# A change to a kernel

A Trainium2 kernel in raw Bass. Each change is traced through the code before it is run; then its result is given, and at the end why.

## The inputs

From the reference program:

~~~python
kernel_name = 'mk_xattn_ffn_d1_seqx_r8_6cf414'
~~~

The reference program's inputs, by name, type and shape:

~~~text
x: float32 [2, 512, 128]
ctx_1024: float32 [2, 77, 128]
L0_xattn_Wq: float32 [128, 128]
L0_xattn_bq: float32 [128]
L0_xattn_Wk: float32 [128, 128]
L0_xattn_bk: float32 [128]
L0_xattn_Wv: float32 [128, 128]
L0_xattn_bv: float32 [128]
L0_ffn_gate_w: float32 [128, 8]
L0_ffn_gate_b: float32 [8]
L0_ffn_w1: float32 [8, 128, 512]
L0_ffn_b1: float32 [8, 512]
L0_ffn_w2: float32 [8, 512, 128]
L0_ffn_b2: float32 [8, 128]
~~~

## The kernel

This version passes the check below. Parts that the changes do not touch are left out, as marked.

~~~python
from contextlib import ExitStack
import concourse.bass as bass
from concourse import mybir
F32 = mybir.dt.float32
BF16 = mybir.dt.bfloat16
F16 = mybir.dt.float16
U32 = mybir.dt.uint32
I32 = mybir.dt.int32
ALU = mybir.AluOpType
ACT = mybir.ActivationFunctionType
AX_X = mybir.AxisListType.X
P = 128
EPS = 1e-5
LOG_TINY = -87.33654
BIG = 4096.0
def xattn_moe_kernel(nc, x, ctx_in, Wq, bq, Wk, bk, Wv, bv, gate_w, gate_b, w1, b1, w2, b2, out):
    B, SQ, D = x.shape
    SKV = ctx_in.shape[1]
    E, _, H = w1.shape
    N = B * SQ
    I = SQ // P
    T = B * I
    S = E - 1
    J = S + T
    C = H // P
    SCALE = 1.0 / float(D) ** 0.5
    EXT = D + E
    ROW = EXT + 2
    RING = 8
    LOG_I, LOG_T, LOG_SQ = (n.bit_length() - 1 for n in (I, T, SQ))
    assert D == P and H == C * P and SKV <= P and B == 2 and E == 8 and T == S + 1
    assert (I, T, SQ) == (1 << LOG_I, 1 << LOG_T, 1 << LOG_SQ)
    rows_dram = nc.dram_tensor("token_rows", [N, ROW], F32).ap()
    with ExitStack() as ctx:
        def sb(name, shape, dt=F32):
            return ctx.enter_context(nc.sbuf_tensor(name, shape, dt))
        def sem(name):
            return ctx.enter_context(nc.semaphore(name))
        bank = [ctx.enter_context(nc.psum_tensor(f"bank{i}", [P, 512], F32)) for i in range(8)]
# ... lines 40 to 51 left out
        before = sb("before", [P, P], BF16)
        ones_bf = sb("ones_bf", [P, P], BF16)
# ... lines 54 to 60 stand in the diff
        token = sb("token", [P, T])
        minus_e = sb("minus_e", [P, E + 1])
# ... lines 63 to 70 left out
        xn, xT = sb("xn", [P, B, I, D]), sb("xT", [P, B, I, P])
        p_sb, pn_sb = sb("p_sb", [P, B, I, SKV]), sb("pn_sb", [P, B, I, SKV])
# ... lines 73 to 80 stand in the diff
        gap, second, pick = sb("gap", [P, T]), sb("second", [P, T]), sb("pick", [P, T])
        first_best, weight, weighted = (sb(n, [P, T]) for n in ("first_best", "weight", "weighted"))
        esum, inv_esum = sb("esum", [P, T]), sb("inv_esum", [P, T])
        r3, f3 = sb("r3", [P, T, E]), sb("f3", [P, T, E])
        chosen = sb("chosen", [P, T + 1, E], BF16)
        ntile, first = sb("ntile", [P, E + 1]), sb("first", [P, E + 1])
        cmp8, cmpj = sb("cmp8", [P, E, T]), sb("cmpj", [1, T, E])
        expert_f = sb("expert_f", [1, T])
        table = sb("table", [1, T + 1], I32)
        rtok, lo, hi = sb("rtok", [P, T], I32), sb("lo", [P, T], I32), sb("hi", [P, T], I32)
# ... lines 91 to 108 stand in the diff
        xb2 = sb("xb2", [P, 2, D])
        y_sb = sb("y_sb", [P, J, D])
        x_loaded = [sem(f"x_loaded{b}") for b in range(B)]
        ctx_loaded, wq_loaded, wk_loaded, wv_loaded = (sem(n) for n in (
            "ctx_loaded", "wq_loaded", "wk_loaded", "wv_loaded"))
        bk_loaded, gate_loaded, experts_loaded, b1_loaded = (sem(n) for n in (
# ... lines 115 to 119 left out
        pool_chain, dve_chain = sem("pool_chain"), sem("dve_chain")
        ident_ready, consts_ready, centre_ready, ones_bf_ready, bv_pad_ready, warm_ready = (sem(n) for n in (
# ... lines 122 to 124 left out
        ctxT_ready, wqT_ready, kT_ready, gwc_ready, score_w_ready, vT_ready, v_ready = (sem(n) for n in (
            "ctxT_ready", "wqT_ready", "kT_ready", "gwc_ready", "score_w_ready", "vT_ready", "v_ready"))
        var_ready, rstd_ready, bv_wide_loaded = sem("var_ready"), sem("rstd_ready"), sem("bv_wide_loaded")
        xn_ready, xT_ps, xT_ready = sem("xn_ready"), sem("xT_ps"), sem("xT_ready")
        s_ps, max_ready, p_ready, pT_ps, pT_ready = (sem(n) for n in (
            "s_ps", "max_ready", "p_ready", "pT_ps", "pT_ready"))
# ... lines 131 to 145 stand in the diff
        xs_ready, xsT_ps, xsT_ready, y_ps, y_ready, y_stored = (sem(n) for n in (
            "xs_ready", "xsT_ps", "xsT_ready", "y_ps", "y_ready", "y_stored"))
        xb2_ready = sem("xb2_ready")
# ... lines 149 to 155 stand in the diff
        def s_tile(b, i, n=SKV + E):
            return s_bank[b][:, i * (SKV + E):i * (SKV + E) + n]
        def x1_tile(b, i):
            return bank[4 + 2 * b + i // 2][:, (i % 2) * EXT:(i % 2 + 1) * EXT]
# ... lines 160 to 163 left out
        def w2_of(j, e, c):
            return w2_sb[:, j + 1, c, :] if j < S else w2_sb[:, bass.ds(e, 1), c, :].rearrange("p a d -> p (a d)")
        def b1_of(j, e, c):
            return b1T[:, j + 1, c:c + 1] if j < S else b1T[:, bass.ds(e, 1), c:c + 1].rearrange("p a c -> p (a c)")
        def b2_of(j, e):
            return b2_wide[:, j + 1, :] if j < S else b2_wide[:, bass.ds(e, 1), :].rearrange("p a d -> p (a d)")
        xsT_bank = [bank[6], bank[0]]
# ... lines 171 to 183 stand in the diff
            sp.dma_start(x_sb[:, 0, :, 0:D], x_dram[0]).then_inc(x_loaded[0], 16)
            sp.dma_start(x_sb[:, 1, :, 0:D], x_dram[1]).then_inc(x_loaded[1], 16)
            sp.dma_start(bk_sb[:, :], bk.rearrange("(d a) -> d a", a=1)).then_inc(bk_loaded, 16)
            sp.dma_start(bq_sb[:, :], bq.rearrange("(d a) -> d a", a=1)).then_inc(bq_loaded, 16)
            sp.dma_start(gw_sb[:, :], gate_w).then_inc(gw_loaded, 16)
            sp.dma_start(bv_col[:, :], bv.rearrange("(d a) -> d a", a=1)).then_inc(bv_col_loaded, 16)
            sp.dma_start(bv_wide[:, 0:D], bv.rearrange("(a d) -> a d", a=1).to_broadcast([SKV, D])).then_inc(bv_wide_loaded, 16)
            sp.dma_start(gb_sb[:, :], gate_b.rearrange("(a e) -> a e", a=1).to_broadcast([P, E])).then_inc(gate_loaded, 16)
            sp.dma_start(b1_sb[:, :], b1.rearrange("e (c q) -> (e c) q", q=P)).then_inc(b1_loaded, 16)
            for lo_e, hi_e in ((1, E // 2), (E // 2, E)):
                sp.dma_start(w1_sb[:, lo_e:hi_e], w1[lo_e:hi_e].rearrange("e d h -> d e h")).then_inc(experts_loaded, 16)
                for e in range(lo_e, hi_e):
# ... lines 196 to 207 stand in the diff
            tiles = sp.value_load(table[0:1, T:T + 1], min_val=T, max_val=J)
            def copy_w1(k):
                e = sp.value_load(table[0:1, k:k + 1], min_val=0, max_val=E - 1)
                sp.dma_start(w1_more[:, k, :], w1_sb[:, bass.ds(e, 1), :].rearrange("p a h -> p (a h)")).then_inc(
                    w1_copied[k], 16)
            sp.wait_ge(experts_loaded, 16 * (2 + S))
            sp.wait_ge(expert0_loaded, 32)
# ... lines 215 to 226 left out
        def _(pool):
            made = [0]
            def step(ins):
                made[0] += 1
                ins.then_inc(pool_chain, 1)
# ... lines 232 to 234 left out
            pool.affine_select(out=ident[:, :], in_=ident[:, :], compare_op=ALU.not_equal, fill=1.0, base=0,
                               pattern=[[-1, P]], channel_multiplier=1).then_inc(ident_ready, 1)
            step(pool.memset(centre[:, :], -1.0 / D))
            pool.wait_ge(pool_chain, made[0])
            pool.affine_select(out=centre[:, :], in_=centre[:, :], compare_op=ALU.not_equal, fill=1.0 - 1.0 / D, base=0,
                               pattern=[[-1, P]], channel_multiplier=1).then_inc(centre_ready, 1)
# ... lines 241 to 246 left out
            def inverse_root(src, dst, b, at):
                pool.wait_ge(var_ready, at)
# ... lines 249 to 252 left out
            pool.affine_select(out=before[:, :], in_=before[:, :], compare_op=ALU.is_gt, fill=0.0, base=0,
                               pattern=[[1, P]], channel_multiplier=-1)
# ... lines 255 to 279 stand in the diff
            def scatter(j):
                pool.wait_ge(y_ready, j + 1)
# ... lines 282 to 290 stand in the diff
            pool.wait_ge(dst_ready, 1)
            def gather_ahead(j):
                if landed(j) > 16:
                    pool.wait_ge(gathered[j % RING], landed(j) - 16)
# ... lines 295 to 308 left out
        def _(act):
# ... lines 310 to 342 left out
            act.activation(vT[:, :, :], bank[2][:, 0:B * SKV].rearrange("p (b s) -> p b s", b=B), ACT.Identity,
                           bias=bv_col[:, 0:1]).then_inc(vT_ready, 1)
# ... lines 345 to 354 left out
            evict_pairs(1, pT, pT_bank, SKV, pT_ps, pT_ready)
            for k in range(2 * B):
# ... lines 357 to 377 stand in the diff
            def relu_half(j):
                e = expert_of(act, j)
                act.wait_ge(act_h_ps, j + 1)
# ... lines 381 to 398 stand in the diff
                    copy_xsT(1)
                elif j + 1 < T:
                    copy_xsT(j + 1)
                    relu_half(j)
                elif j + 1 < J:
                    with act.If(tiles <= j + 1):
                        relu_half(j)
                    with act.Else():
                        copy_xsT(j + 1)
                        relu_half(j)
                        step_and_next(j + 1)
# ... lines 410 to 417 stand in the diff
            def step(ins):
                made[0] += 1
                ins.then_inc(dve_chain, 1)
                return made[0]
            def settled(at=None):
                dve.wait_ge(dve_chain, made[0] if at is None else at)
            def over_e(a, n=E):
                return a.unsqueeze(2).to_broadcast([a.shape[0], a.shape[1], n])
            def over_t(a, n=T):
                return a.unsqueeze(1).to_broadcast([a.shape[0], n, a.shape[1]])
            def variance(src, b, stats, mv, varp):
                for i in range(I):
                    last = step(dve.bn_stats(stats[:, b * I + i, :], src(i)))
# ... lines 431 to 474 left out
            def first_stats(k):
                t = 2 * k
                dve.wait_ge(x1_ps, k + 1)
                dve.bn_stats(stats2[:, t, :], x1_tile(t // I, t % I)[:, 0:D])
            def second_stats(k):
                t = 2 * k + 1
                dve.bn_stats(stats2[:, t, :], x1_tile(t // I, t % I)[:, 0:D]).then_inc(stats_ready, 1)
# ... lines 482 to 493 stand in the diff
                means_at = pair_mean(k)
            first_stats(2)
# ... lines 496 to 503 left out
            def normalized_logits(b):
                dve.wait_ge(x1_ready, 2 * (b + 1))
                dve.wait_ge(rstd_ready, B + b + 1)
                ts = slice(b * I, (b + 1) * I)
                return step(dve.tensor_tensor(zr[:, ts, :], rows[:, b, :, D:EXT], over_e(rstd2[:, ts], E), ALU.mult))
            def logits(b, zr_at):
                ts = slice(b * I, (b + 1) * I)
                settled(zr_at)
                return step(dve.tensor_tensor(z[:, ts, :], zr[:, ts, :], over_t(gb_sb[:, :], I), ALU.add))
            def best_of(b, z_at):
                settled(z_at)
                return [step(dve.max(top[:, t, :], z[:, t, :])) for t in range(b * I, (b + 1) * I)]
# ... lines 516 to 531 stand in the diff
            indices(I - 1, best_at[I - 1])
# ... lines 533 to 536 left out
            dve.tensor_tensor(zd[:, :, :], top[:, :, :], over_e(top[:, :, 0], 8), ALU.subtract).then_inc(zd_ready, 1)
            settled()
            step(dve.scalar_tensor_tensor(out=second[:, :], in0=gap[:, :], scalar=LOG_TINY, in1=top_at[:, :, 1],
                                          op0=ALU.is_gt, op1=ALU.mult))
            settled()
            dve.tensor_tensor(pick[:, :], second[:, :], top_at[:, :, 0], ALU.max).then_inc(pick_ready, 1)
# ... lines 543 to 549 stand in the diff
            settled(first_at)
            dve.tensor_tensor(weight[:, :], first_best[:, :], ez[:, :, 1], ALU.max).then_inc(weight_ready, 1)
            settled(esum_at)
            dve.reciprocal(inv_esum[:, :], esum[:, :]).then_inc(esum_ready, 1)
# ... lines 554 to 633 stand in the diff
                dve.wait_ge(dve_h_ps, j + 1)
                for c in range(HALF, C):
                    dve.tensor_scalar(hT[:, j % 2, c], dve_h_bank[j % 2][:, (c - HALF) * P:(c - HALF + 1) * P],
                                      b1_of(j, e, c), 0.0, ALU.add, ALU.max).then_inc(dve_h_ready, 1)
            def add_b2(j):
# ... lines 639 to 662 stand in the diff
                    add_residual(0)
                elif j + 1 < T:
                    scale_rows(j + 1)
                    add_b2(j - 1)
                    add_residual(j - 2)
                    relu_half(j)
                elif j + 1 < J:
                    with dve.If(tiles <= j + 1):
                        finish(j)
                    with dve.Else():
                        scale_rows(j + 1)
                        add_b2(j - 1)
                        add_residual(j - 2)
                        relu_half(j)
                        step_and_next(j + 1)
                else:
                    finish(j)
            def finish(j):
# ... lines 681 to 683 left out
                add_b2(j)
# ... lines 685 to 694 stand in the diff
                for _ in range(n):
                    pe.matmul(to[:, 0:P], ones_bf[:, :], ones_bf[:, :], start=True, stop=True)
# ... lines 697 to 700 left out
            for b in range(B):
                ins = pe.transpose(bank[0][:, b * SKV:(b + 1) * SKV], ctx_sb[:, b, :], ident[0:SKV, 0:SKV])
# ... lines 703 to 780 left out
            rank = bank[2][:, 0:(T + 1) * E]
            pe.matmul(rank, ones_bf[0:1, :], skip0[:, :, :].rearrange("a t e -> a (t e)"), start=True, stop=False,
                      skip_group_check=True)
            for t in range(T):
                pe.matmul(rank[:, (t + 1) * E:], ones_bf[:, :],
                          chosen[:, t, :].unsqueeze(1).to_broadcast([P, T - t, E]),
                          start=False, stop=False, skip_group_check=True)
# ... lines 788 to 810 stand in the diff
                    pe.wait_ge(w1_copied[j - S], 16)
                pe.wait_ge(xsT_ready, j + 1)
                for c in range(C):
                    to, at, done = ((act_h_bank, c, act_h_ps) if c < HALF else (dve_h_bank, c - HALF, dve_h_ps))
# ... lines 815 to 849 stand in the diff
                elif j + 1 < T:
                    layer1(j)
                    turn_x(j + 1)
                    layer2(j - 1)
                elif j + 1 < J:
                    layer1(j)
                    with pe.If(tiles <= j + 1):
                        layer2(j - 1)
                        layer2(j)
                    with pe.Else():
                        turn_x(j + 1)
                        layer2(j - 1)
                        step_and_next(j + 1)
                else:
                    layer1(j)
# ... lines 865 to 874 stand in the diff
    import numpy as _np
# ... lines 876 to 889 left out
~~~

## The check

Each version is built for the chip and then run in the instruction-level simulator with its race detector on. The run must end, and the outputs must be finite and agree with the reference within bounds. A version can fail by a data race, a semaphore race, a deadlock, NaN or inf, wrong values, a read of memory that it has not written, or a refusal by the build. The simulator fills memory that was never written with NaN and refuses most reads of bytes that still belong to an earlier tile. The race detector takes semaphore waits and drains, with what follows from them, as order. Queue order serves between TensorE's matmuls and transposes, except in the row-tile case below; on another engine it does not order a compute instruction's write after an earlier compute instruction's read, whatever the distance. It also counts as data races, when nothing orders them, two engines on one PSUM bank and 32-partition quadrant, reads included; two matmuls from different row tiles of one tiling mode into one bank and quadrant; and two Pool instructions in which different Q7 cores both read or both write the same 16 partitions, the cores being counted from each operand's start partition. A wait on an engine's compute instruction covers its earlier compute instructions. Most reads of SBUF or PSUM bytes last written under another tensor's name are refused, padding included.

## Change 1, to the kernel above

~~~diff
--- before.py
+++ after.py
@@ -54,7 +54,7 @@
         half = sb("half", [P, I])
         lo_iota = sb("lo_iota", [P, P], F16)
         e_iota = sb("e_iota", [P, E])
-        j_iota = sb("j_iota", [P, J])
+        j_iota = sb("j_iota", [P, T])
         j_less_e = sb("j_less_e", [1, T, E])
         thr = sb("thr", [P, T])
         skip0 = sb("skip0", [1, T + 1, E], BF16)
@@ -73,8 +73,7 @@
         nsmax, ssum, sinv = (sb(n, [P, B, I]) for n in ("nsmax", "ssum", "sinv"))
         pT = sb("pT", [SKV, B, I, P])
         rows = sb("rows", [P, B, I, ROW])
-        stats2, mv2, varp2, rstd2 = (sb("stats2", [P, T, 6]), sb("mv2", [P, T, 2]), sb("varp2", [P, T]),
-                                     sb("rstd2", [P, T]))
+        stats2, varp2, rstd2 = sb("stats2", [P, T, 6]), sb("varp2", [P, T]), sb("rstd2", [P, T])
         zr = sb("zr", [P, T, E])
         z, zd, ez = sb("z", [P, T, E]), sb("zd", [P, T, E]), sb("ez", [P, T, E])
         top, top_at = sb("top", [P, T, 8]), sb("top_at", [P, T, 8], U32)
@@ -91,18 +90,17 @@
         ftok, tile_of = sb("ftok", [P, T]), sb("tile_of", [P, T])
         own_tile, from_own = sb("own_tile", [P, T]), sb("from_own", [P, T])
         moved = sb("moved", [P, T])
-        lo_f, away = sb("lo_f", [P, T]), sb("away", [P, T, P], F16)
-        hit = sb("hit", [P, T, 2, J], F16)
+        chosen_token, own_token = sb("chosen_token", [P, T, S], F16), sb("own_token", [P, T, S], F16)
+        own, own_scale = sb("own", [P, T, S]), sb("own_scale", [P, T, 3, S], BF16)
+        hit, hit_token = sb("hit", [P, T, T]), sb("hit_token", [P, T, T], F16)
+        hit_scale = sb("hit_scale", [P, T, 3, T], BF16)
+        scale, scale_part, scale_rest = sb("scale", [P, T]), sb("scale_part", [P, T, 3], BF16), sb("scale_rest", [P, T])
+        slot_scale = sb("slot_scale", [P, J])
         lo_hot = sb("lo_hot", [P, T, P], F16)
         src_row, dst_row = sb("src_row", [P, J], U32), sb("dst_row", [P, J], U32)
-        emptyv = sb("emptyv", [P, J])
-        row_int, part_p, part_b, part_i, part_pb = (sb(n, [P, J], I32) for n in ("row_int", "part_p", "part_b", "part_i", "part_pb"))
-        part_ie = sb("part_ie", [P, J])
+        empty = sb("empty", [P, J])
         b2_wide = sb("b2_wide", [P, E, D])
-        neg_mean, own_scale = sb("neg_mean", [P, T]), sb("own_scale", [P, T])
-        centred = sb("centred", [P, T, D])
-        first_hot = sb("first_hot", [P, T, P])
-        own_mask, home_hot = sb("own_mask", [P, T]), sb("home_hot", [P, T, P])
+        home_hot = sb("home_hot", [P, T, P])
         gat = sb("gat", [P, J, ROW])
         xs, xsT = sb("xs", [P, 2, D]), sb("xsT", [P, 2, P])
         hT = sb("hT", [P, 2, C, P])
@@ -131,15 +129,18 @@
         pn_ready, x1_ps, stats_ready = sem("pn_ready"), sem("x1_ps"), sem("stats_ready")
         xg_ready, x1_ready, zd_ready, ez_ready = (sem(n) for n in ("xg_ready", "x1_ready", "zd_ready", "ez_ready"))
         pick_ready, weight_ready, esum_ready = sem("pick_ready"), sem("weight_ready"), sem("esum_ready")
-        lo_f_ready, away_ready, act_hot_ready = sem("lo_f_ready"), sem("away_ready"), sem("act_hot_ready")
-        lo_ready, pool_hot_ready, means_ready = sem("lo_ready"), sem("pool_hot_ready"), sem("means_ready")
-        chosen_ready, rank_ps, hot_ready, slot_ps = (sem(n) for n in (
-            "chosen_ready", "rank_ps", "hot_ready", "slot_ps"))
-        rows_ready, rows_stored = sem("rows_ready"), sem("rows_stored")
+        lo_ready, dve_hot_ready, pool_hot_ready = sem("lo_ready"), sem("dve_hot_ready"), sem("pool_hot_ready")
+        chosen_ready, rank_ps, chosen_token_ready, scale_ready, parts_ready = (sem(n) for n in (
+            "chosen_ready", "rank_ps", "chosen_token_ready", "scale_ready", "parts_ready"))
+        rows_stored = sem("rows_stored")
+        own_token_ready, own_ps, own_scale_ready, own_scale_ps = (sem(n) for n in (
+            "own_token_ready", "own_ps", "own_scale_ready", "own_scale_ps"))
+        hit_token_ready, late_ps, hit_scale_ready, late_scale_ps = (sem(n) for n in (
+            "hit_token_ready", "late_ps", "hit_scale_ready", "late_scale_ps"))
         src_ready, dst_ready, table_ready = sem("src_ready"), sem("dst_ready"), sem("table_ready")
-        neg_mean_ready, centred_ready, own_scale_ready = sem("neg_mean_ready"), sem("centred_ready"), sem("own_scale_ready")
-        act_first_ready, dve_first_ready = sem("act_first_ready"), sem("dve_first_ready")
-        own_mask_ready, act_home_ready, dve_home_ready = sem("own_mask_ready"), sem("act_home_ready"), sem("dve_home_ready")
+        late_src_ready = sem("late_src_ready")
+        own_ready, act_home_ready, dve_home_ready, home_ps = (sem(n) for n in (
+            "own_ready", "act_home_ready", "dve_home_ready", "home_ps"))
         gathered = [sem(f"gathered{k}") for k in range(RING)]
         w1_copied = [sem(f"w1_copied{k}") for k in range(T)]
         late_stored = [sem(f"late_stored{j}") for j in range(T, J)]
@@ -149,7 +150,7 @@
         act_h_ps, act_h_ready, dve_h_ps, dve_h_ready = (sem(n) for n in (
             "act_h_ps", "act_h_ready", "dve_h_ps", "dve_h_ready"))
         x_dram = x.rearrange("b (p i) d -> b p i d", i=I)
-        rows_store = rows_dram.rearrange("(p t) c -> p t c", t=T)
+        rows_store = rows_dram.rearrange("(b p i) c -> b p (i c)", b=B, i=I)
         out_dram = out.rearrange("b s d -> (b s) d")
         s_bank = [bank[0], bank[1]]
         pT_bank, xT_bank = [[bank[2], bank[0]], [bank[3], bank[1]]], [[bank[6], bank[7]], [bank[4], bank[5]]]
@@ -171,13 +172,14 @@
         act_h_bank, dve_h_bank = [bank[4], bank[2]], [bank[5], bank[3]]
         y_bank = [bank[7], bank[1]]
         HALF = C // 2
-        POOL_HOT, ACT_HOT = 3, 2
-        GATHERED_FIRST = list(range(1, RING))
+        POOL_HOT = 1
         def landed(j):
             return 16 * (j // RING + (1 if j % RING else 0))
-        ACT_FIRST, DVE_FIRST, FIRST_ORDER = (3, 4, 1, 2), (0, 5, 6, 7), (3, 0, 4, 1, 5, 2, 6, 7)
-        ACT_HOME, DVE_HOME, HOME_ORDER, HOME_EARLY = (0, 1, 2, 3), (4, 5, 6, 7), (0, 1, 4, 2, 5, 3, 6, 7), 3
-        WARM_START, WARM_CTX, WARM_WQ, WARM_ROUTER, WARM_RANK = 28, 9, 5, 80, 44
+        ACT_HOME, DVE_HOME, HOME_ORDER = (0, 1, 2, 3, 4, 5), (6, 7), (0, 1, 6, 2, 7, 3, 4, 5)
+        home_bank = bank[7][:, 0:EXT + 1]
+        own_slot, own_slot_scale = bank[3][:, 0:S], bank[6][:, 0:3 * S].rearrange("p (k j) -> p k j", k=3)
+        late_slot, late_slot_scale = bank[1][:, 0:T], bank[1][:, T:4 * T].rearrange("p (k j) -> p k j", k=3)
+        WARM_START, WARM_CTX, WARM_WQ, WARM_ROUTER, WARM_RANK, WARM_OWN, WARM_HOME = 28, 9, 5, 80, 28, 6, 8
         block = ctx.enter_context(nc.Block())
         @block.sync
         def _(sp):
@@ -196,12 +198,7 @@
                     sp.dma_start(w2_sb[:, e], w2[e].rearrange("(c p) d -> p c d", p=P)).then_inc(experts_loaded, 16)
             sp.dma_start(b2_wide[:, :, :], b2.rearrange("e d -> (e d)").rearrange("(a f) -> a f", a=1)
                          .to_broadcast([P, E * D])).then_inc(b2_loaded, 16)
-            for b in range(B):
-                sp.wait_ge(x1_ready, 2 * (b + 1))
-                sp.dma_start(rows_store[:, b * I:(b + 1) * I, 0:EXT], rows[:, b, :, 0:EXT]).then_inc(rows_stored, 16)
-            sp.wait_ge(means_ready, B)
-            sp.wait_ge(rows_ready, 1)
-            sp.dma_start(rows_store[:, :, EXT:], rows[:, :, :, EXT:].rearrange("p b i c -> p (b i) c")).then_inc(rows_stored, 16)
+            sp.wait_ge(rows_stored, 16 * B)
             sp.dma_start(w1_sb[:, 0], w1[0]).then_inc(expert0_loaded, 16)
             sp.dma_start(w2_sb[:, 0], w2[0].rearrange("(c p) d -> p c d", p=P)).then_inc(expert0_loaded, 16)
             sp.wait_ge(table_ready, 1)
@@ -255,25 +252,35 @@
             pool.memset(minus_e[:, :], -1.0)
             pool.memset(ntile[:, 0:1], 0.0)
             pool.memset(chosen[:, T, :], 0.0)
-            for tensor, pattern, base, scale in ((lo_iota, [[1, P]], 0, 0), (e_iota, [[1, E]], 0, 0), (j_iota, [[1, J]], 0, 0),
-                                                 (j_less_e, [[1, T], [-1, E]], S - 1, 0), (thr, [[P, T]], P, 0),
-                                                 (token, [[1, T]], 0, T)):
-                at = tensor[:, :, :] if tensor is j_less_e else tensor[:, :]
-                last = pool.iota(at, pattern=pattern, base=base, channel_multiplier=scale,
+            for tensor, pattern, base, step_p in ((lo_iota, [[1, P]], 0, 0), (e_iota, [[1, E]], 0, 0), (j_iota, [[1, T]], S, 0),
+                                                  (j_less_e, [[1, T], [-1, E]], S - 1, 0), (thr, [[P, T]], P, 0),
+                                                  (token, [[SQ, B], [1, I]], 1, I)):
+                at = (tensor[:, :, :] if tensor is j_less_e else
+                      tensor[:, :].rearrange("p (b i) -> p b i", b=B) if tensor is token else tensor[:, :])
+                last = pool.iota(at, pattern=pattern, base=base, channel_multiplier=step_p,
                                  allow_small_or_imprecise_dtypes=True)
             last.then_inc(consts_ready, 1)
             for b in range(B):
                 inverse_root(varp2, rstd2, b, B + b + 1)
+            pool.wait_ge(chosen_ready, 1)
+            pool.tensor_tensor(chosen_token[:, :, :], chosen[:, 0:T, 1:], token[:, :].unsqueeze(2).to_broadcast([P, T, S]),
+                               ALU.mult).then_inc(chosen_token_ready, 1)
             pool.wait_ge(weight_ready, 1)
             step(pool.tensor_tensor(weighted[:, :], weight[:, :], rstd2[:, :], ALU.mult))
             pool.wait_ge(pool_chain, made[0])
             pool.wait_ge(esum_ready, 1)
-            pool.tensor_tensor(rows[:, :, :, EXT + 1], weighted[:, :].rearrange("p (b i) -> p b i", b=B),
-                               inv_esum[:, :].rearrange("p (b i) -> p b i", b=B), ALU.mult).then_inc(rows_ready, 1)
+            pool.tensor_tensor(scale[:, :], weighted[:, :], inv_esum[:, :], ALU.mult).then_inc(scale_ready, 1)
+            pool.wait_ge(scale_ready, 1)
+            step(pool.tensor_copy(scale_part[:, :, 0], scale[:, :]))
             pool.wait_ge(lo_ready, 1)
             for t in range(T - POOL_HOT, T):
                 ins = pool.tensor_scalar(lo_hot[:, t, :], lo_iota[:, :], lo[:, t:t + 1], None, ALU.is_equal)
             ins.then_inc(pool_hot_ready, 1)
+            pool.wait_ge(pool_chain, made[0])
+            step(pool.tensor_tensor(scale_part[:, :, 1], scale[:, :], scale_part[:, :, 0], ALU.subtract))
+            step(pool.tensor_tensor(scale_rest[:, :], scale[:, :], scale_part[:, :, 0], ALU.subtract))
+            pool.wait_ge(pool_chain, made[0])
+            pool.tensor_tensor(scale_part[:, :, 2], scale_rest[:, :], scale_part[:, :, 1], ALU.subtract).then_inc(parts_ready, 1)
             def gather(j):
                 pool.indirect_dma_start(gat[:, j, :], None, rows_dram,
                                         bass.IndirectOffsetOnAxis(src_row[:, j:j + 1], 0)).then_inc(gathered[j % RING], 16)
@@ -282,9 +289,12 @@
                 pool.indirect_dma_start(out_dram, bass.IndirectOffsetOnAxis(dst_row[:, j:j + 1], 0), y_sb[:, j, :], None,
                                         bounds_check=N - 1, oob_is_err=False).then_inc(
                                             y_stored if j < T else late_stored[j - T], 16)
-            pool.wait_ge(rows_stored, 16 * (B + 1))
+            pool.wait_ge(rows_stored, 16 * B)
             pool.wait_ge(src_ready, 1)
-            for j in GATHERED_FIRST:
+            for j in range(1, S):
+                gather(j)
+            pool.wait_ge(late_src_ready, 1)
+            for j in range(S, RING):
                 gather(j)
             pool.wait_ge(table_ready, 1)
             tiles = pool.value_load(table[0:1, T:T + 1], min_val=T, max_val=J)
@@ -357,21 +367,12 @@
                 act.wait_ge(stats_ready, k + 1)
                 act.copy(rows[:, k // 2, k % 2 * 2:k % 2 * 2 + 2, 0:EXT],
                          bank[4 + k][:, 0:2 * EXT].rearrange("p (i d) -> p i d", i=2)).then_inc(x1_ready, 1)
-            act.wait_ge(neg_mean_ready, 1)
-            for t in range(T):
-                act.wait_ge(x1_ready, t // 2 + 1)
-                act.activation(centred[:, t, :], rows[:, t // I, t % I, 0:D], ACT.Identity,
-                               bias=neg_mean[:, t:t + 1]).then_inc(centred_ready, 1)
+            for b in range(B):
+                act.wait_ge(x1_ready, 2 * (b + 1))
+                act.wait_ge(var_ready, B + b + 1)
+                act.dma_start(rows_store[b], rows[:, b].rearrange("p i c -> p (i c)")).then_inc(rows_stored, 16)
             act.wait_ge(zd_ready, 1)
             act.activation(ez[:, :, :], zd[:, :, :], ACT.Exp).then_inc(ez_ready, 1)
-            act.wait_ge(consts_ready, 1)
-            act.wait_ge(lo_f_ready, 1)
-            mine = range(T - POOL_HOT - ACT_HOT, T - POOL_HOT)
-            for t in mine:
-                act.activation(away[:, t, :], lo_iota[:, :], ACT.Abs, bias=lo_f[:, t:t + 1], scale=-1.0).then_inc(away_ready, 1)
-            for k, t in enumerate(mine):
-                act.wait_ge(away_ready, k + 1)
-                act.activation(lo_hot[:, t, :], away[:, t, :], ACT.Relu, bias=1.0, scale=-1.0).then_inc(act_hot_ready, 1)
             def copy_xsT(j):
                 act.wait_ge(xsT_ps, j + 1)
                 act.copy(xsT[:, j % 2], xsT_bank[j % 2][:, 0:P]).then_inc(xsT_ready, 1)
@@ -381,18 +382,11 @@
                 for c in range(HALF):
                     act.activation(hT[:, j % 2, c], act_h_bank[j % 2][:, c * P:(c + 1) * P], ACT.Relu,
                                    bias=b1_of(j, e, c)).then_inc(act_h_ready, 1)
-            act.wait_ge(own_scale_ready, 1)
-            act.wait_ge(act_hot_ready, ACT_HOT)
-            for t in ACT_FIRST:
-                if t not in mine:
-                    act.wait_ge(hot_ready, 1)
-                act.mul(first_hot[:, t, :], lo_hot[:, t, :], own_scale[:, t:t + 1]).then_inc(act_first_ready, 1)
-            act.wait_ge(own_mask_ready, 1)
+            act.wait_ge(own_ready, 1)
+            act.wait_ge(dve_hot_ready, 1)
             act.wait_ge(pool_hot_ready, 1)
             for t in ACT_HOME:
-                act.mul(home_hot[:, t, :], lo_hot[:, t, :], own_mask[:, t:t + 1]).then_inc(act_home_ready, 1)
-            act.wait_ge(table_ready, 1)
-            tiles = act.value_load(table[0:1, T:T + 1], min_val=T, max_val=J)
+                act.mul(home_hot[:, t, :], lo_hot[:, t, :], own[:, t, 0:1]).then_inc(act_home_ready, 1)
             def step_and_next(j):
                 if j == 0:
                     relu_half(0)
@@ -410,8 +404,11 @@
                 else:
                     relu_half(j)
             copy_xsT(0)
-            for j in range(T):
+            for j in range(S):
                 step_and_next(j)
+            act.wait_ge(table_ready, 1)
+            tiles = act.value_load(table[0:1, T:T + 1], min_val=T, max_val=J)
+            step_and_next(S)
         @block.vector
         def _(dve):
             made = [0]
@@ -482,12 +479,12 @@
             def pair_mean(k):
                 dve.wait_ge(stats_ready, k + 1)
                 for t in (2 * k, 2 * k + 1):
-                    at = step(dve.bn_aggr(mv2[:, t, :], stats2[:, t, :]))
+                    at = step(dve.bn_aggr(rows[:, t // I, t % I, EXT:], stats2[:, t, :]))
                 return at
             def batch_variance(b, means_at):
                 settled(means_at)
                 ts = slice(b * I, (b + 1) * I)
-                dve.tensor_scalar(varp2[:, ts], mv2[:, ts, 1], EPS, None, ALU.add).then_inc(var_ready, 1)
+                dve.tensor_scalar(varp2[:, ts], rows[:, b, :, EXT + 1], EPS, None, ALU.add).then_inc(var_ready, 1)
             for k in range(2):
                 first_stats(k)
                 second_stats(k)
@@ -516,16 +513,11 @@
             def indices(t, top_ready_at):
                 settled(top_ready_at)
                 return step(dve.max_index(top_at[:, t, :], top[:, t, :], z[:, t, :]))
-            def keep_means(b):
-                dve.tensor_copy(rows[:, b, :, EXT], mv2[:, b * I:(b + 1) * I, 0]).then_inc(means_ready, 1)
             zr_at = normalized_logits(0)
-            dve.tensor_scalar(neg_mean[:, :], mv2[:, :, 0], -1.0, None, ALU.mult).then_inc(neg_mean_ready, 1)
             z_at = logits(0, zr_at)
-            keep_means(0)
             best_at = best_of(0, z_at)
             for i in range(I - 2):
                 indices(i, best_at[i])
-            keep_means(1)
             zr_at = normalized_logits(1)
             indices(I - 2, best_at[I - 2])
             z_at = logits(1, zr_at)
@@ -543,7 +535,6 @@
             dve.wait_ge(pick_ready, 1)
             dve.tensor_tensor(chosen[:, 0:T, :], over_t(e_iota[:, :]), over_e(pick[:, :]),
                               ALU.is_equal).then_inc(chosen_ready, 1)
-            step(dve.tensor_scalar(own_tile[:, :], pick[:, :], -1.0, None, ALU.add))
             first_at = step(dve.tensor_tensor(first_best[:, :], second[:, :], top_at[:, :, 0], ALU.is_le))
             dve.wait_ge(ez_ready, 1)
             esum_at = step(dve.tensor_reduce(esum[:, :], ez[:, :, :], AX_X, ALU.add))
@@ -554,80 +545,86 @@
             rank = bank[2][:, 0:(T + 1) * E].rearrange("p (t e) -> p t e", e=E)
             dve.wait_ge(rank_ps, 1)
             step(dve.tensor_tensor(r3[:, :, :], rank[:, 0:T, :], chosen[:, 0:T, :], ALU.mult))
-            step(dve.tensor_tensor(cmp8[:, :, :], over_e(rank[:, T, :], T), over_t(thr[:, :], E), ALU.is_gt))
-            settled(made[0] - 1)
+            settled()
             with nc.allow_low_precision("ranks are whole numbers below 2**24"):
-                step(dve.tensor_reduce(rtok[:, :], r3[:, :, :], AX_X, ALU.add))
-            settled(made[0] - 1)
-            step(dve.tensor_reduce(ntile[:, 1:], cmp8[:, :, :], AX_X, ALU.add))
-            settled(made[0] - 1)
+                rtok_at = step(dve.tensor_reduce(rtok[:, :], r3[:, :, :], AX_X, ALU.add))
+            settled(rtok_at)
             dve.tensor_single_scalar(lo[:, :], rtok[:, :], P - 1, ALU.bitwise_and).then_inc(lo_ready, 1)
+            dve.wait_ge(chosen_token_ready, 1)
+            dve.scalar_tensor_tensor(out=own_token[:, :, :], in0=over_e(rtok[:, :], S), scalar=float(P), in1=chosen_token[:, :, :],
+                                     op0=ALU.is_lt, op1=ALU.mult).then_inc(own_token_ready, 1)
+            dve.wait_ge(lo_ready, 1)
+            for t in range(T - POOL_HOT):
+                ins = dve.tensor_scalar(lo_hot[:, t, :], lo_iota[:, :], lo[:, t:t + 1], None, ALU.is_equal)
+            ins.then_inc(dve_hot_ready, 1)
+            dve.scalar_tensor_tensor(out=own[:, :, :], in0=over_e(rtok[:, :], S), scalar=float(P), in1=chosen[:, 0:T, 1:],
+                                     op0=ALU.is_lt, op1=ALU.mult).then_inc(own_ready, 1)
+            dve.wait_ge(own_ps, 1)
+            dve.tensor_scalar(src_row[:, 0:S], own_slot, -1.0, 0.0, ALU.add, ALU.max).then_inc(src_ready, 1)
+            dve.wait_ge(parts_ready, 1)
+            dve.wait_ge(own_ready, 1)
+            dve.tensor_tensor(own_scale[:, :, :, :], own[:, :, :].unsqueeze(2).to_broadcast([P, T, 3, S]),
+                              scale_part[:, :, :].unsqueeze(3).to_broadcast([P, T, 3, S]), ALU.mult).then_inc(own_scale_ready, 1)
+            empty_at = step(dve.tensor_scalar(empty[:, 0:S], own_slot, 0.0, BIG, ALU.is_equal, ALU.mult))
+            settled(empty_at)
+            step(dve.scalar_tensor_tensor(out=dst_row[:, 0:S], in0=own_slot, scalar=-1.0, in1=empty[:, 0:S],
+                                          op0=ALU.add, op1=ALU.add))
+            dve.wait_ge(dve_hot_ready, 1)
+            dve.wait_ge(pool_hot_ready, 1)
+            for t in DVE_HOME:
+                dve.tensor_scalar(home_hot[:, t, :], lo_hot[:, t, :], own[:, t, 0:1], None, ALU.mult).then_inc(dve_home_ready, 1)
+            cmp_at = step(dve.tensor_tensor(cmp8[:, :, :], over_e(rank[:, T, :], T), over_t(thr[:, :], E), ALU.is_gt))
             hi_at = step(dve.tensor_single_scalar(hi[:, :], rtok[:, :], P.bit_length() - 1, ALU.arith_shift_right))
-            settled(made[0] - 1)
+            own_tile_at = step(dve.tensor_scalar(own_tile[:, :], pick[:, :], -1.0, None, ALU.add))
+            settled(cmp_at)
+            ntile_at = step(dve.tensor_reduce(ntile[:, 1:], cmp8[:, :, :], AX_X, ALU.add))
+            settled(own_tile_at)
+            from_at = step(dve.tensor_tensor(from_own[:, :], own_tile[:, :], hi[:, :], ALU.add))
+            settled(ntile_at)
             first_at = step(dve.tensor_tensor_scan(first[:, :], minus_e[:, :], ntile[:, :], float(E), ALU.add, ALU.add))
-            settled(hi_at)
-            dve.wait_ge(lo_ready, 1)
-            dve.tensor_copy(lo_f[:, :], lo[:, :]).then_inc(lo_f_ready, 1)
-            step(dve.tensor_tensor(from_own[:, :], own_tile[:, :], hi[:, :], ALU.add))
+            dve.wait_ge(own_scale_ps, 1)
+            own_sum_at = step(dve.tensor_reduce(slot_scale[:, 0:S], own_slot_scale.rearrange("p k j -> p j k"), AX_X, ALU.add))
             settled(first_at)
             f3_at = step(dve.tensor_tensor(f3[:, :, :], chosen[:, 0:T, :], over_t(first[:, 0:E]), ALU.mult))
-            settled(hi_at)
-            dve.wait_ge(lo_ready, 1)
-            for t in range(T - POOL_HOT - ACT_HOT):
-                if t == 1:
-                    settled(f3_at)
-                    ftok_at = step(dve.tensor_reduce(ftok[:, :], f3[:, :, :], AX_X, ALU.add))
-                if t == 2:
-                    settled(ftok_at)
-                    moved_at = step(dve.scalar_tensor_tensor(out=moved[:, :], in0=hi[:, :], scalar=0.0, in1=ftok[:, :],
-                                                             op0=ALU.is_gt, op1=ALU.mult))
-                step(dve.tensor_scalar(lo_hot[:, t, :], lo_iota[:, :], lo[:, t:t + 1], None, ALU.is_equal))
-            settled(moved_at)
-            tile_at = step(dve.tensor_tensor(tile_of[:, :], from_own[:, :], moved[:, :], ALU.add))
-            settled(tile_at)
-            step(dve.tensor_tensor(hit[:, :, 1, :], over_e(tile_of[:, :], J), over_t(j_iota[:, :]), ALU.is_equal))
-            dve.wait_ge(rows_ready, 1)
-            dve.scalar_tensor_tensor(out=own_scale[:, :], in0=tile_of[:, :], scalar=0.0,
-                                     in1=rows[:, :, :, EXT + 1].rearrange("p b i -> p (b i)"),
-                                     op0=ALU.is_equal, op1=ALU.mult).then_inc(own_scale_ready, 1)
-            settled()
-            dve.tensor_tensor(hit[:, :, 0, :], hit[:, :, 1, :], over_e(token[:, :], J), ALU.mult).then_inc(hot_ready, 1)
-            cmpj_at = step(dve.tensor_tensor(cmpj[:, :, :], over_t(first[0:1, 1:]), j_less_e[:, :, :], ALU.is_le))
-            dve.tensor_scalar(own_mask[:, :], tile_of[:, :], 0.0, None, ALU.is_equal).then_inc(own_mask_ready, 1)
-            def scale_one_hot(t):
-                dve.tensor_scalar(first_hot[:, t, :], lo_hot[:, t, :], own_scale[:, t:t + 1], None, ALU.mult).then_inc(
-                    dve_first_ready, 1)
-            dve.wait_ge(own_scale_ready, 1)
-            scale_one_hot(DVE_FIRST[0])
-            dve.wait_ge(slot_ps, 1)
-            dve.tensor_copy(src_row[:, :], bank[3][:, 0:J]).then_inc(src_ready, 1)
-            dve.wait_ge(pool_hot_ready, 1)
-            for t in DVE_FIRST[1:]:
-                scale_one_hot(t)
-            row_at = step(dve.tensor_copy(row_int[:, :], bank[3][:, 0:J]))
-            step(dve.tensor_scalar(emptyv[:, :], bank[3][:, J:2 * J], -BIG, BIG, ALU.mult, ALU.add))
-            settled(cmpj_at)
-            step(dve.tensor_reduce(expert_f[:, :], cmpj[:, :, :], AX_X, ALU.add))
-            step(dve.tensor_scalar(table[:, T:T + 1], first[0:1, E:E + 1], float(E), None, ALU.add))
-            settled(made[0] - 1)
-            dve.tensor_scalar(table[:, 0:T], expert_f[:, :], float(E - 1), None, ALU.min).then_inc(table_ready, 1)
-            settled(row_at)
-            step(dve.tensor_scalar(part_p[:, :], row_int[:, :], LOG_T, LOG_I, ALU.arith_shift_right, ALU.arith_shift_left))
-            step(dve.tensor_scalar(part_b[:, :], row_int[:, :], I, LOG_SQ - LOG_I, ALU.bitwise_and, ALU.arith_shift_left))
-            step(dve.tensor_single_scalar(part_i[:, :], row_int[:, :], I - 1, ALU.bitwise_and))
-            settled(made[0] - 1)
-            step(dve.tensor_tensor(part_pb[:, :], part_p[:, :], part_b[:, :], ALU.add))
-            settled(made[0] - 1)
-            step(dve.tensor_tensor(part_ie[:, :], part_i[:, :], emptyv[:, :], ALU.add))
-            settled()
-            dve.tensor_tensor(dst_row[:, :], part_pb[:, :], part_ie[:, :], ALU.add).then_inc(dst_ready, 1)
-            dve.wait_ge(own_mask_ready, 1)
-            for t in DVE_HOME:
-                dve.tensor_scalar(home_hot[:, t, :], lo_hot[:, t, :], own_mask[:, t:t + 1], None, ALU.mult).then_inc(
-                    dve_home_ready, 1)
+            settled(f3_at)
+            ftok_at = step(dve.tensor_reduce(ftok[:, :], f3[:, :, :], AX_X, ALU.add))
+            settled(ftok_at)
+            moved_at = step(dve.scalar_tensor_tensor(out=moved[:, :], in0=hi[:, :], scalar=0.0, in1=ftok[:, :],
+                                                     op0=ALU.is_gt, op1=ALU.mult))
+            def home_rows():
+                dve.wait_ge(home_ps, 1)
+                settled(own_sum_at)
+                dve.tensor_scalar(xs[:, 0], home_bank[:, 0:D], home_bank[:, EXT:EXT + 1], slot_scale[:, 0:1], ALU.subtract,
+                                  ALU.mult).then_inc(xs_ready, 1)
+            def late_hits():
+                settled(moved_at)
+                tile_at = step(dve.tensor_tensor(tile_of[:, :], from_own[:, :], moved[:, :], ALU.add))
+                settled(tile_at)
+                hit_at = step(dve.tensor_tensor(hit[:, :, :], over_e(tile_of[:, :], T), over_t(j_iota[:, :]), ALU.is_equal))
+                settled(hit_at)
+                dve.tensor_tensor(hit_token[:, :, :], hit[:, :, :], over_e(token[:, :], T), ALU.mult).then_inc(hit_token_ready, 1)
+            def late_rows():
+                dve.wait_ge(late_ps, 1)
+                dve.tensor_scalar(src_row[:, S:], late_slot, -1.0, 0.0, ALU.add, ALU.max).then_inc(late_src_ready, 1)
+                dve.tensor_tensor(hit_scale[:, :, :, :], hit[:, :, :].unsqueeze(2).to_broadcast([P, T, 3, T]),
+                                  scale_part[:, :, :].unsqueeze(3).to_broadcast([P, T, 3, T]), ALU.mult).then_inc(hit_scale_ready, 1)
+            def late_goals():
+                dve.wait_ge(late_scale_ps, 1)
+                empty_at = step(dve.tensor_scalar(empty[:, S:], late_slot, 0.0, BIG, ALU.is_equal, ALU.mult))
+                step(dve.tensor_reduce(slot_scale[:, S:], late_slot_scale.rearrange("p k j -> p j k"), AX_X, ALU.add))
+                settled(empty_at)
+                dve.scalar_tensor_tensor(out=dst_row[:, S:], in0=late_slot, scalar=-1.0, in1=empty[:, S:],
+                                         op0=ALU.add, op1=ALU.add).then_inc(dst_ready, 1)
+            def late_table():
+                step(dve.tensor_tensor(cmpj[:, :, :], over_t(first[0:1, 1:]), j_less_e[:, :, :], ALU.is_le))
+                tiles_at = step(dve.tensor_scalar(table[:, T:T + 1], first[0:1, E:E + 1], float(E), None, ALU.add))
+                settled(tiles_at - 1)
+                expert_at = step(dve.tensor_reduce(expert_f[:, :], cmpj[:, :, :], AX_X, ALU.add))
+                settled(expert_at)
+                dve.tensor_scalar(table[:, 0:T], expert_f[:, :], float(E - 1), None, ALU.min).then_inc(table_ready, 1)
             def scale_rows(j):
                 dve.wait_ge(gathered[j % RING], landed(j))
-                dve.tensor_scalar(xs[:, j % 2], gat[:, j, 0:D], gat[:, j, EXT:EXT + 1], gat[:, j, EXT + 1:EXT + 2], ALU.subtract,
+                dve.tensor_scalar(xs[:, j % 2], gat[:, j, 0:D], gat[:, j, EXT:EXT + 1], slot_scale[:, j:j + 1], ALU.subtract,
                                   ALU.mult).then_inc(xs_ready, 1)
             def relu_half(j):
                 e = expert_of(dve, j)
@@ -639,24 +636,23 @@
                 e = expert_of(dve, j)
                 if j >= 2:
                     dve.wait_ge(y_ready, j - 1)
-                dve.tensor_tensor(xb2[:, j % 2], gat[:, j, 0:D], b2_of(j, e), ALU.add).then_inc(xb2_ready, 1)
+                dve.tensor_tensor(xb2[:, j % 2], home_bank[:, 0:D] if j == 0 else gat[:, j, 0:D], b2_of(j, e), ALU.add).then_inc(xb2_ready, 1)
             def add_residual(j):
-                if j == 0:
-                    dve.wait_ge(y_ps, 1)
-                    dve.tensor_tensor(y_sb[:, 0, :], y_bank[0][:, 0:D], b2_of(0, None), ALU.add).then_inc(y_ready, 1)
-                    return
-                dve.wait_ge(xb2_ready, j)
+                dve.wait_ge(xb2_ready, j + 1)
                 dve.wait_ge(y_ps, j + 1)
                 dve.tensor_tensor(y_sb[:, j, :], y_bank[j % 2][:, 0:D], xb2[:, j % 2], ALU.add).then_inc(y_ready, 1)
             def step_and_next(j):
                 if j == 0:
                     scale_rows(1)
                     relu_half(0)
+                    late_rows()
                 elif j == 1:
                     scale_rows(2)
+                    late_goals()
                     dve.wait_ge(xsT_ps, 2)
                     scale_rows(3)
                     relu_half(1)
+                    late_table()
                 elif j == 2:
                     relu_half(2)
                     add_b2(1)
@@ -685,10 +681,14 @@
                 add_residual(j - 1)
                 add_residual(j)
             dve.wait_ge(b2_loaded, 16)
+            home_rows()
+            add_b2(0)
+            late_hits()
+            for j in range(S):
+                step_and_next(j)
             dve.wait_ge(table_ready, 1)
             tiles = dve.value_load(table[0:1, T:T + 1], min_val=T, max_val=J)
-            for j in range(T):
-                step_and_next(j)
+            step_and_next(S)
         @block.tensor
         def _(pe):
             def keep_warm(n, to):
@@ -788,23 +788,32 @@
             pe.matmul(rank, before[:, :], chosen[:, :, :].rearrange("p t e -> p (t e)"), start=False, stop=True,
                       skip_group_check=True).then_inc(rank_ps, 1)
             keep_warm(WARM_RANK, bank[0])
-            pe.wait_ge(hot_ready, 1)
+            pe.wait_ge(own_token_ready, 1)
+            pe.wait_ge(dve_hot_ready, 1)
             pe.wait_ge(pool_hot_ready, 1)
-            pe.wait_ge(act_hot_ready, ACT_HOT)
             for t in range(T):
-                ins = pe.matmul(bank[3][:, 0:2 * J], lo_hot[:, t, :], hit[:, t].rearrange("p a j -> p (a j)"),
-                                start=t == 0, stop=t == T - 1)
-            ins.then_inc(slot_ps, 1)
-            pe.wait_ge(centred_ready, T)
-            for k, t in enumerate(FIRST_ORDER):
-                if t in ACT_FIRST:
-                    pe.wait_ge(act_first_ready, ACT_FIRST.index(t) + 1)
-                else:
-                    pe.wait_ge(dve_first_ready, DVE_FIRST.index(t) + 1)
-                ins = pe.matmul(xsT_bank[0][:, 0:P], centred[:, t, :], first_hot[:, t, :], start=k == 0, stop=k == T - 1)
-            ins.then_inc(xsT_ps, 1)
+                ins = pe.matmul(own_slot, lo_hot[:, t, :], own_token[:, t], start=t == 0, stop=t == T - 1)
+            ins.then_inc(own_ps, 1)
+            keep_warm(WARM_OWN, bank[0])
+            def bring_home(part):
+                for t in part:
+                    if t in ACT_HOME:
+                        pe.wait_ge(act_home_ready, ACT_HOME.index(t) + 1)
+                    else:
+                        pe.wait_ge(dve_home_ready, DVE_HOME.index(t) + 1)
+                    ins = pe.matmul(home_bank, home_hot[:, t, :], rows[:, t // I, t % I, 0:EXT + 1],
+                                    start=t == HOME_ORDER[0], stop=t == HOME_ORDER[-1])
+                return ins
+            bring_home(HOME_ORDER[:2])
+            pe.wait_ge(own_scale_ready, 1)
+            for t in range(T):
+                ins = pe.matmul(own_slot_scale.rearrange("p k j -> p (k j)"), lo_hot[:, t, :],
+                                own_scale[:, t].rearrange("p k j -> p (k j)"), start=t == 0, stop=t == T - 1)
+            ins.then_inc(own_scale_ps, 1)
+            bring_home(HOME_ORDER[2:]).then_inc(home_ps, 1)
+            keep_warm(WARM_HOME, bank[0])
             def turn_x(j):
-                pe.wait_ge(xs_ready, j)
+                pe.wait_ge(xs_ready, j + 1)
                 pe.transpose(xsT_bank[j % 2][:, 0:P], xs[:, j % 2], ident[:, :]).then_inc(xsT_ps, 1)
             def layer1(j):
                 if j >= S:
@@ -815,35 +824,43 @@
                     ins = pe.matmul(to[j % 2][:, at * P:(at + 1) * P], w1_of(j, c), xsT[:, j % 2], start=True, stop=True)
                     if c in (HALF - 1, C - 1):
                         ins.then_inc(done, 1)
-            def bring_home(part):
-                for t in part:
-                    if t in ACT_HOME:
-                        pe.wait_ge(act_home_ready, ACT_HOME.index(t) + 1)
-                    else:
-                        pe.wait_ge(dve_home_ready, DVE_HOME.index(t) + 1)
-                    pe.matmul(y_bank[0][:, 0:D], home_hot[:, t, :], rows[:, t // I, t % I, 0:D],
-                              start=t == HOME_ORDER[0], stop=False)
+            def late_slots():
+                pe.wait_ge(hit_token_ready, 1)
+                for t in range(T):
+                    ins = pe.matmul(late_slot, lo_hot[:, t, :], hit_token[:, t], start=t == 0, stop=t == T - 1)
+                ins.then_inc(late_ps, 1)
+            def late_scales():
+                pe.wait_ge(hit_scale_ready, 1)
+                for t in range(T):
+                    ins = pe.matmul(late_slot_scale.rearrange("p k j -> p (k j)"), lo_hot[:, t, :],
+                                    hit_scale[:, t].rearrange("p k j -> p (k j)"), start=t == 0, stop=t == T - 1)
+                ins.then_inc(late_scale_ps, 1)
             def layer2(j):
                 e = expert_of(pe, j)
                 if j == S:
                     pe.wait_ge(expert0_loaded, 32)
-                if j >= 2:
+                if j == 0:
+                    pe.wait_ge(xb2_ready, 1)
+                elif j == 1:
+                    pe.wait_ge(dst_ready, 1)
+                else:
                     pe.wait_ge(y_ready, j - 1)
                 for c in range(C):
                     if c < HALF:
                         pe.wait_ge(act_h_ready, HALF * j + c + 1)
                     else:
                         pe.wait_ge(dve_h_ready, (C - HALF) * j + c - HALF + 1)
-                    ins = pe.matmul(y_bank[j % 2][:, 0:D], hT[:, j % 2, c], w2_of(j, e, c), start=j > 0 and c == 0, stop=c == C - 1)
+                    ins = pe.matmul(y_bank[j % 2][:, 0:D], hT[:, j % 2, c], w2_of(j, e, c), start=c == 0, stop=c == C - 1)
                     if j == 0 and c == HALF - 1:
                         turn_x(1)
                 ins.then_inc(y_ps, 1)
             def step_and_next(j):
                 if j == 0:
-                    bring_home(HOME_ORDER[:HOME_EARLY])
+                    turn_x(0)
                     layer1(0)
-                    bring_home(HOME_ORDER[HOME_EARLY:])
+                    late_slots()
                     layer2(0)
+                    late_scales()
                 elif j == 1:
                     turn_x(2)
                     layer1(1)
@@ -865,10 +882,11 @@
                     layer2(j - 1)
                     layer2(j)
             pe.wait_ge(experts_loaded, 16 * (2 + S))
+            for j in range(S):
+                step_and_next(j)
             pe.wait_ge(table_ready, 1)
             tiles = pe.value_load(table[0:1, T:T + 1], min_val=T, max_val=J)
-            for j in range(T):
-                step_and_next(j)
+            step_and_next(S)
 _INS = ['x', 'ctx_1024', 'L0_xattn_Wq', 'L0_xattn_bq', 'L0_xattn_Wk', 'L0_xattn_bk', 'L0_xattn_Wv', 'L0_xattn_bv',
         'L0_ffn_gate_w', 'L0_ffn_gate_b', 'L0_ffn_w1', 'L0_ffn_b1', 'L0_ffn_w2', 'L0_ffn_b2']
 def kernel(**inputs):
~~~

### Trace

1. The hunks in order.
 - j_iota shrinks to [P,T].
 - mv2 goes; `bn_aggr` writes `rows[..., EXT:]`.
 - New SBUF: chosen_token, own_token, own, own_scale, hit*, scale*, slot_scale, empty.
 - Semaphores are renamed.
 - rows_store becomes `(b p i)`.
 - PSUM: own_slot bank 3, own_slot_scale bank 6, late slots bank 1, home_bank bank 7.
 - SP loses the row stores; ACT issues them.
 - Pool: token iota, chosen_token, scale and its three bf16 parts, gathers in two groups.
 - ACT: home_hot for six tiles; table load later.
 - DVE: routing split into own and late halves.
 - PE: own slots, home rows, own scales, late slots, late scales.

2. Sizes. B=2, E=8, S=7, T=8, J=15, I=4, SQ=512, N=1024, D=128, EXT=136, ROW=138. own_slot is 7 columns; own_slot_scale 21; late_slot 0:8 and late_slot_scale 8:32 of bank 1; home_bank 137. All are within 512 fp32. SBUF loses centred and first_hot (4 KiB each per partition), so space shrinks.

3. Token numbers. x is read as `b (p i) d`, so tile t=b*I+i, partition p holds row 512b+4p+i. Token iota: pattern [[512,2],[1,4]], base 1, channel 4 gives that plus 1, so 1..1024. rows_store `(b p i)` keeps the same order. Is fp16 exact up to 1024? Yes, integers to 2048 are exact. lo_hot is F16 and hit_token F16, so the matmul yields the exact token+1, or 0 for an empty slot. src = max(v-1,0); dst = v-1, plus 4096 when empty, giving 4095 > 1023, dropped by bounds_check. Both are consistent.

4. bn_aggr output `rows[:, b, i, EXT:]` is 2 wide: mean, variance. batch_variance reads column EXT+1 after `settled`. ACT's copy writes 0:EXT only: disjoint. The ACT DMA waits `x1_ready 2(b+1)` and `var_ready B+b+1`; var_ready's instruction is after the aggr, so columns 136:138 are complete. rows_stored reaches 32; Pool waits 32 and SP 32. Two DMAs share a semaphore, but only the sum of both is awaited.

5. Mixed matmul dtypes: `own_slot_scale` uses lo_hot F16 with own_scale BF16. Both are 2-byte; neither is fp32. In the old code lo_hot F16 met hit F16 and first_hot fp32 met centred fp32. No skill page states that F16 and BF16 may not meet. Values: hot 1.0 in F16 times bf16 parts in fp32 is exact. home_hot is fp32 with fp32 rows.

6. Scale parts. part0=bf16(scale); wait pool_chain; part1=bf16(scale-part0); rest=scale-part0; part2=bf16(rest-part1). The sum is accurate to about 2^-24. The pool_chain waits cover each: `made[0]` after part0 and after the pair. Does the Pool scale chain's first wait on its own `scale_ready` order scale? Yes. weighted uses rstd2, written by Pool earlier through inverse_root; that line is unchanged.

7. Pool two-instruction rule: two Pool instructions that nothing orders, in which *different* cores both read or both write the same 16 partitions. All operands start at partition 0, so core k serves the same partitions.

8. DVE chain. rtok settled, then lo on lo_ready. own_token reads rtok (settled) and chosen_token (waited). `over_e(rtok, S)` is [P,T,S], in1 [P,T,S]. is_lt 128 times token gives the own tile. lo_hot for t 0..6 on DVE after lo_ready; t=7 on Pool. `own` reads chosen, whose writer chosen_ready is DVE's own. Is that ordered? chosen_token_ready follows Pool's wait on chosen_ready, so the wait implies it; r3 earlier also sits behind rank_ps. Column j of own_slot is expert j+1 with rank < 128. pick's expert 0 gives no own tile; skip0 presumably shifts rank so its tokens lie beyond, those lines being unchanged.

9. For expert-0 tokens: own_tile=-1, from_own=-1+hi, moved=(hi>0)*ftok. chosen[...,0]*first[0] is the same formula as before. Late tiles satisfy tile_of ≥7: j_iota base S, 8 entries 7..14. The hit compares these. Own tokens have tile 0..6, so no hit. Late slots 7..14 map to src_row[S:], 8 wide. Right.

10. own_ps wait, then src_row 0:S from PSUM bank 3. own_slot is then read for empty and dst_row; when is bank 3 rewritten? dve_h_bank[1] is bank 3, layer1(1), which follows turn_x(2) on xs_ready 3, issued by DVE after those reads. xs_ready on scale_rows(2) covers earlier DVE instructions. Safe.

11. Bank 6: own_slot_scale, xsT_bank[0] is bank 6. turn_x(0) waits xs_ready 1, issued after own_sum (`settled(own_sum_at)`). Safe. Own_sum waits own_scale_ps. PE's next bank 6 write is turn_x(0). Earlier readers of bank 6 (x1 pair k=2, ACT copy) precede x1_ready; own_scale matmul waits own_scale_ready, which DVE issues after esum and others that wait ez_ready on ACT, after the copies. Closed. Bank 7 home writes wait act_home_ready, issued by ACT after those copies; stats reads on DVE precede.

12. keep_warm on bank 0 after own_ps: other bank 0 user is xsT_bank[1], turn_x(1), later on PE. Column tile and row tile are the full array. ACT's old reads of bank 0 end long before. Closed.

13. Bank 7: home_bank read by home_rows on DVE (xs), add_b2(0) (xb2), then layer2(0) overwrites y_bank[0]. `layer2(0)` waits xb2_ready 1: covers both. tensor_scalar with scalar1 from PSUM `home_bank[:, EXT:EXT+1]`, in0 from PSUM, scalar2 in SBUF, both fp32: pointer scalars do not count as tensor inputs. Held/hang rule needs two SBUF tensors; not met. ACT does not touch bank 7 then.

14. Bank 1: late slots written in step 0 of PE after layer1(0). Who uses bank 1? y_bank[1], layer2(1), waits dst_ready. dst_ready follows late_goals's reads, the reduce included since a wait covers earlier ones. late_slots' `start` at t=0 clears the bits of bank 1; late_scales then `start=True` on columns 8:32 clears bits, but late_slot group is finished and data stays. late_scales waits hit_scale_ready, which follows the late_rows read on DVE, so no PE write meets a DVE read there. DVE then reads late_slot in late_goals after late_scale_ps. No collision.

15. Deadlock test. DVE: home_rows waits home_ps; PE bring_home needs act_home (own_ready, dve_hot, pool_hot) and dve_home, both before; own_scale_ready needs parts_ready from Pool, which needs lo_ready, scale. Fine. PE step 0: turn_x(0) xs 1; layer1(0) xsT_ready 1 from ACT copy_xsT(0); late_slots needs hit_token, before DVE's step 0. layer2(0) includes turn_x(1) waiting xs_ready 2: DVE scale_rows(1) waits gathered[1], from src_ready: free. DVE relu_half(0) then late_rows needs late_ps, issued before layer2. Step 1: DVE scale_rows(2), late_goals waits late_scale_ps, PE after layer2(0), which needs hT from ACT and DVE relu_half(0): done. PE turn_x(2) needs xs 3: done; layer1(1). DVE `xsT_ps 2` is turn_x(1): done. scale_rows(3), relu_half(1), late_table: table_ready.

16. Pool meanwhile: gathers 1..6, late_src_ready, gather 7 (ring 7), table_ready wait, then dst_ready, then scatters. landed(7)=16 on ring slot 7; gather 8 uses slot 0, landed(8)=16; slot 0 unused before, so condition not >16. landed(j) formula matches. y_ready needs no scatter in between; y_sb is J wide. Table arrives before DVE steps 2+: DVE gather 7 awaited at step 6's scale_rows(7). Fine. SP waits table after rows_stored.

17. xb2 counts: add_b2(0) is the first, so add_residual(j) waits j+1; previously it skipped 0. add_b2(1) at j=2 reuses slot 1; add_b2(2) waits y_ready 1. Step 2 still needs add_residual(0), in left-out or printed lines: "add_residual(0)" appears. xs WAR: scale_rows(2) overwrites xs[0], read by turn_x(0); DVE waits gathered 2 only, yet relu_half(0) waited dve_h_ps 1, after turn_x(0) on PE. scale_rows(3) waits xsT_ps 2. Covered.

18. tensor_scalar writing src_row U32 from fp32 with max 0: conversion of whole numbers. dst_row written in two parts; the first only `step`ped, dst_ready covers it. Partial-range write of `scale` by Pool is read by Pool only. lo_hot Pool tile read by ACT home t=7? t=7 is DVE_HOME, waited pool_hot. own_scale AP has four dims, [P,T,3,S] broadcast: three free dims, and scale_part likewise; hit_scale the same. The reduce over "p j k" strided reads is legal. `rows` 4-byte EXT+1 = 137 moving columns.

19. Forecast: the riskiest access is late_slot in bank 1 against layer2(1), closed by `pe.wait_ge(dst_ready, 1)`; next is home_bank against layer2(0), closed by `xb2_ready`. No fault was found; residual doubt rests on operand rules for F16 against BF16 matmuls and on left-out lines.

Verdict before the run: it passes the check (chance of passing: 77 in 100).

### Result

The version passed the check. It also gave the right result on a Trainium2 chip.

## Why change 1 passed

A near version failed with a data race:

~~~text
PsumBankConflict: PSUM bank conflict (core 0): PE WRITE(bank3) and the earlier DVE READ(bank3) both use PSUM bank 3, partitions 0-31, and nothing orders them: the earlier instruction is DVE instruction #101 and engine PE is only synchronized with DVE instructions through #100.
Prior Instruction I-1203 : DVE TensorScalarPtr out=[dt.float32@empty_set:[[15, 128], [1, 7]]] in=[dt.float32@bank3_set:[[512, 128], [1, 7]], 0, 4096] op0=AluOpType.is_equal reverse0=False op1=AluOpType.mult reverse1=False apply_transpose=False is_tensor_scalar_addr=False is_scalar_tensor_tensor=False is_tensor_tensor_scan=False negate_second_output=False  update:S[dve_chain]++1
[cut]
~~~

From that version to this one:

~~~diff
--- before.py
+++ after.py
@@ -178,5 +178,5 @@
         ACT_HOME, DVE_HOME, HOME_ORDER = (0, 1, 2, 3, 4, 5), (6, 7), (0, 1, 6, 2, 7, 3, 4, 5)
         home_bank = bank[7][:, 0:EXT + 1]
-        own_slot, own_slot_scale = bank[3][:, 0:S], bank[3][:, S:4 * S].rearrange("p (k j) -> p k j", k=3)
+        own_slot, own_slot_scale = bank[3][:, 0:S], bank[6][:, 0:3 * S].rearrange("p (k j) -> p k j", k=3)
         late_slot, late_slot_scale = bank[1][:, 0:T], bank[1][:, T:4 * T].rearrange("p (k j) -> p k j", k=3)
         WARM_START, WARM_CTX, WARM_WQ, WARM_ROUTER, WARM_RANK, WARM_OWN, WARM_HOME = 28, 9, 5, 80, 28, 6, 8
~~~

The easiest place to break is the gap between `own_scale_ready` and the DVE read of `own_slot` that follows it. DVE increments the semaphore on the `own_scale` multiply, and its next instruction, `empty_at`, reads `own_slot` in bank 3. The latest DVE signal that PE waits for before the `own_slot_scale` matmuls is `own_scale_ready`, so nothing orders those matmuls after the `empty_at` read or the `dst_row` read behind it.

The near version put `own_slot_scale` in bank 3 as well. Its message shows the `is_equal`, 4096 `mult` read of seven bank 3 columns as DVE #101, with PE synchronized only through #100, which is likely the `own_scale` multiply. The PE instruction is cut, but it is likely the first `own_slot_scale` matmul. Disjoint columns do not help: by the check and the Trainium skill's PSUM page, two engines conflict by bank and 32-partition quadrant.

Here `bank[6][:, 0:3 * S]` moves the write away. The same DVE reads remain. PE next writes bank 3 in `layer1(1)`, after `turn_x(2)` waits for `xs_ready` 3, which DVE issues later than both reads. Bank 6 is next written by `turn_x(0)`, whose `xs_ready` 1 follows `settled(own_sum_at)`.

The trace in hindsight. Step 10 decided it, with step 11: it named the later `own_slot` reads and the `xs_ready` wait before bank 3 is rewritten, and step 11 cleared bank 6. Neither remarked that the `own_slot_scale` matmuls may run during those reads, and step 19 ranked bank 1 as riskiest.

Step 17 is false in "add_b2(1) at j=2 reuses slot 1": `add_b2(0)` uses slot 0, so this is the first use of slot 1, and the first reuse is `add_b2(2)` on slot 0. Step 18's "Partial-range write of `scale`" is also a slip: Pool writes all of `scale[:, :]` in one instruction.

Step 8's "skip0 presumably shifts rank" was a guess, and step 12's old bank 0 reads rest on left-out lines. The result settles the F16 by BF16 matmul doubt, in simulator and on the chip.

To carry over. When a change makes TensorE write a second result while VectorE still reads an earlier one, check whether both share a PSUM bank and quadrant, and whether the semaphore TensorE waits on is incremented before VectorE's last read.
